# Two-layer cross-attention with image tokens over sixteen batch items

A Trainium2 kernel in Tile, and a series of changes to it. Each change is traced through the code, then its result is given.

The kernel runs 80 attention slots for each of two layers, one slot per batch item and group of four heads, and writes the projected result of the second layer with its residual. TensorE forms products from rounded operands and their remainders, ScalarE and VectorE evacuate PSUM and do the softmax work, GpSimd does elementwise SBUF work, and DMAs move keys and queries through DRAM scratch into the stacks `qs` and `ks`. Projections, key, value and closing steps are Python generators in `tasks`; `fill` resumes them between the parts of a slot by smallest due time under a cost budget, and `get` runs one to its end when its result is needed. Most SBUF buffers come from `buf`, whose first call on a tag, other than `wB`, `wD`, `vr` and `raw`, creates a fixed ring of tiles that later calls take in turn. Traced accesses order the instructions on a tile, so a ring slot is safe only if its last reader is traced before the next writer.

## The inputs

The reference program's inputs, by name, type and shape:

~~~text
x: float32 [16, 256, 320]
ctx_2048: float32 [16, 256, 512]
fside_S_0: float32 [256]
L0_xattn_Wq: float32 [320, 320]
L0_xattn_Wk: float32 [512, 320]
L0_xattn_Wv: float32 [512, 320]
L0_xattn_Wk_ip: float32 [512, 320]
L0_xattn_Wv_ip: float32 [512, 320]
L0_xattn_Wout: float32 [320, 320]
L0_xattn_bout: float32 [320]
L1_xattn_W_q: float32 [320, 320]
L1_xattn_W_k: float32 [512, 320]
L1_xattn_W_v: float32 [512, 320]
L1_xattn_W_k_ip: float32 [512, 320]
L1_xattn_W_v_ip: float32 [512, 320]
L1_xattn_W_out: float32 [320, 320]
L1_xattn_b_out: float32 [320]
~~~

## The kernel

This version passes the check below.

~~~python
from contextlib import ExitStack
import concourse.bass as bass
import concourse.tile as tile
from concourse import mybir
from concourse.masks import make_identity
from concourse._compat import with_exitstack
F32 = mybir.dt.float32
FR = mybir.dt.float32r
AF = mybir.ActivationFunctionType
ALU = mybir.AluOpType
AX = mybir.AxisListType
PSUM = bass.MemoryType.PSUM
DRAM = bass.MemoryType.DRAM
B = 16
S = 256
H = 20
HP = 24
D = 16
CP = 384
E = 512
T0 = 77
NIP = 4
BI = B * NIP
T1 = S - NIP
DUP = S // 2 - NIP
SCALE = 0.25
EPS2 = 1e-24
NG = H // 4
KS0 = 127
KS1 = 50
XROW = 48
SIZES = dict(RAW=2, KST=2, NP=4, NR=4, CTA=2, CTB=2, WB=4, M=2)
NS = B * NG
LEAD = 4
RATE = (3900, 3500)
PINNED = {getattr(mybir.EngineType, e) for e in ("PE",)}
BANKS = {"T": 2, "P": 1, "X": 3}
@with_exitstack
def xattn2(
    ctx: ExitStack,
    tc: tile.TileContext,
    xT_d: bass.AP,
    cT_d: bass.AP,
    cip_d: bass.AP,
    cipT_d: bass.AP,
    mk_d: bass.AP,
    wq0_d: bass.AP,
    wk0_d: bass.AP,
    wki0_d: bass.AP,
    wv0_d: bass.AP,
    wvi0_d: bass.AP,
    wo0_d: bass.AP,
    bo0_d: bass.AP,
    wq1_d: bass.AP,
    wk1_d: bass.AP,
    wki1_d: bass.AP,
    wv1_d: bass.AP,
    wvi1_d: bass.AP,
    wo1_d: bass.AP,
    bo1_d: bass.AP,
    ind0_d: bass.AP,
    tmask_d: bass.AP,
    bmask_d: bass.AP,
    kmask_d: bass.AP,
    out_d: bass.AP,
):
    nc = tc.nc
    f = lambda ap: ap.bitcast(F32)
    mm = nc.tensor.matmul
    def dma(out, in_):
        nc.sync.dma_start(*(f(ap) if ap.dtype == FR else ap for ap in (out, in_)))
    const = ctx.enter_context(tc.tile_pool(name="const", bufs=1))
    dram = ctx.enter_context(tc.tile_pool(name="dram", bufs=1, space=DRAM))
    ps = ctx.enter_context(tc.tile_pool(name="ps", bufs=2, space=PSUM))
    sb = ctx.enter_context(tc.tile_pool(name="sb", bufs=2))
    def bank(tag="X"):
        return ps.tile([128, 512], F32, tag=tag, name=tag, bufs=BANKS[tag])
    def scores():
        return ps.tile([128, 1024], F32, tag="S", name="S", bufs=1).rearrange("p (h t) -> p h t", h=4)
    words, slots = {"ctb": 1024, "cta": 1024, "raw": 512, "rawc": 512, "kb": 768, "si": 256, "mt": S, "mx": 2, "kst": 4 * S, "rs": 2 * S}, {}
    def buf(tag, shape, dtype=F32, bufs=1, name=None):
        if tag in ("wB", "wD", "vr", "raw"):
            return sb.tile(shape, dtype, tag=tag, name=name or tag, bufs=bufs)
        size = 1
        for d in shape[1:]:
            size *= d
        if tag not in slots:
            slots[tag] = [0, dtype] + [const_tile([128, max(size, words.get(tag, 0))], f"{tag}_{i}", dtype) for i in range(bufs)]
        n, kind, *ring = slots[tag]
        assert kind == dtype and len(ring) == bufs, tag
        slots[tag][0] += 1
        t = ring[n % bufs][: shape[0], :size]
        names = "abcd"[: len(shape) - 1]
        if len(names) > 1:
            t = t.rearrange(f"p ({' '.join(names)}) -> p {' '.join(names)}", **dict(zip(names, shape[1:])))
        return t
    def const_tile(shape, tag, dtype=F32):
        return const.tile(shape, dtype, tag=tag, name=tag)
    kd = [dram.tile([B // 2, 3, CP, 2, S], F32, name="kd0"), dram.tile([B, 3, CP, 1, S], F32, name="kd1")]
    vipd = dram.tile([BI, CP], F32, name="vipd")
    x1d = dram.tile([B, CP, S], F32, name="x1d")
    ident = const_tile([128, 128], "ident")
    make_identity(nc, ident)
    ident_r = const_tile([128, 128], "ident_r", FR)
    nc.scalar.copy(ident_r, ident)
    tmask = const_tile([128, 7], "tmask")
    dma(tmask, tmask_d)
    def halves(hi, lo, src):
        nc.scalar.copy(hi, src)
        nc.vector.tensor_sub(lo, src, f(hi))
    def in_turn(parts, wait, tag="raw"):
        ahead = []
        for src, hi, lo in list(parts) + [(None, None, None)]:
            if src is not None:
                raw = buf(tag, [128, 512], bufs=2)
                shape = src.shape
                raw = raw[:, : shape[1]] if len(shape) == 2 else raw.rearrange("p (k n) -> p k n", k=shape[1])
                dma(raw, src)
                ahead.append((hi, lo, raw))
            if len(ahead) > 1 or (src is None and ahead):
                halves(*ahead.pop(0))
            if wait:
                yield 0, wait
    def weights(w_d, tag, half=None, wait=0, raw="raw"):
        rows, n = w_d.shape
        kt = rows // 128
        w = buf(tag, [128, 2, kt, n], FR)
        yield from in_turn([(w_d[k * 128 : (k + 1) * 128], w[:, 0, k], w[:, 1, k]) for k in range(kt)], wait, raw)
        if half is not None:
            nc.vector.tensor_scalar_mul(w[:, 1, 2], f(w[:, 1, 2]), half)
        return lambda s, k, m=slice(None): w[:, s, k, m]
    def weights_by_column(w_d, wait=0, raw="raw"):
        parts = [buf("wB", [128, 2, 4, 128], FR, bufs=SIZES["WB"]) for m in range(3)]
        src = w_d.rearrange("(k p) n -> p k n", p=128)
        yield from in_turn([(src[:, :, m * 128 : (m + 1) * 128], w[:, 0], w[:, 1]) for m, w in enumerate(parts)], wait, raw)
        return lambda s, k, m: parts[m.start // 128][:, s, k]
    def weights_by_row(w_d, wait=0, raw="raw"):
        parts = [buf("wD", [128, 2, 2, 320], FR, bufs=2) for j in range(2)]
        yield from in_turn(
            [(w_d[k * 128 : k * 128 + 128], parts[k // 2][:, 0, k % 2], parts[k // 2][:, 1, k % 2]) for k in range(4)], wait, raw
        )
        return lambda s, k: parts[k // 2][:, s, k % 2]
    def now(gen):
        while True:
            try:
                next(gen)
            except StopIteration as e:
                return e.value
    def prod(out, lhs, rhs, kt):
        terms = [(k, a, b) for k in range(kt) for a, b in ((0, 0), (0, 1), (1, 0))]
        first = last = None
        for i, (k, a, b) in enumerate(terms):
            last = mm(out, lhs(a, k), rhs(b, k), start=i == 0, stop=i == len(terms) - 1)
            first = first or last
        return first, last
    def context(b, n, wait=0):
        tiles, parts = [], []
        for k in range(0, 4, 3 - n):
            src = cT_d[:, b * S : (b + n) * S].rearrange("(k p) t -> p k t", p=128)[:, k : k + 3 - n]
            ct = buf("cta" if n == 1 or k < 2 else "ctb", [128, 2, 512], FR, bufs=SIZES["CTA" if n == 1 or k < 2 else "CTB"], name="ct")
            split = lambda t: t.rearrange("p (k t) -> p k t", t=n * S)
            parts.append((src, split(ct[:, 0]), split(ct[:, 1])))
            tiles.append(ct)
        yield from in_turn(parts, wait, "rawc")
        if n == 2:
            return lambda s, k: tiles[k][:, s].rearrange("p (b t) -> p b t", b=2)
        return lambda s, k: tiles[k // 2][:, s, (k % 2) * S : (k % 2 + 1) * S]
    ct0 = {0: now(context(0, 2))}
    wk0 = now(weights(wk0_d, "wA"))
    wki0 = now(weights_by_column(wki0_d))
    qs = [const_tile([128, 4, S], f"qs{i}", FR) for i in range(SIZES["NR"])]
    ks = [const_tile([128, 4, S], f"ks{i}", FR) for i in range(SIZES["NR"])]
    ind0 = buf("raw", [128, 512], bufs=SIZES["RAW"], name="ind0")[:2, :S]
    dma(ind0, ind0_d)
    ind0r = buf("mt", [8, S], FR, name="ind0r")[:2]
    nc.scalar.copy(ind0r, ind0)
    for i in range(SIZES["NR"]):
        nc.gpsimd.memset(f(ks[i]), 0.0)
        nc.gpsimd.memset(f(qs[i]), 0.0)
        dma(ks[i][XROW + T0 : KS0], ind0r.unsqueeze(1).to_broadcast([2, 4, S]))
    V0W, V1W = 17, 22
    vr = [buf("vr", [128, 3, H * V0W + 16], bufs=3) for i in range(3)]
    vcols = lambda v, w: v[:, :, : H * w].rearrange("p t (h e) -> p t h e", e=w)
    for v in vr:
        nc.gpsimd.memset(v, 0.0)
        for t in range(2):
            nc.vector.tensor_scalar_add(
                vcols(v, V0W)[:, t, :, 16], vcols(v, V0W)[:, t, :, 16], tmask[:, t : t + 1]
            )
        nc.vector.memset(vcols(v, V0W)[:, 2, :, 16], 1.0)
    wq, wo, wv0, wvi0 = [now(weights(wq0_d, "wE", tmask[:, 3:4]))], [], [], []
    mk = const_tile([128, 8], "mk")
    dma(mk, mk_d)
    bo = const_tile([128, 2, 3], "bo")
    dma(bo[:, 0, :], bo0_d)
    dma(bo[:, 1, :], bo1_d)
    zone = const_tile([128, 32], "zone")
    nc.vector.memset(zone, 0.0)
    nc.vector.memset(zone[:, 21:22], 1.0)
    hsn = const_tile([128, 3, 8, 2, 16], "hsn")
    rn = const_tile([128, BI], "rn")
    kip = const_tile([128, 2, 3, BI], "kip", FR)
    bmask = const_tile([128, CP], "bmask")
    kmask = const_tile([128, 3, 32], "kmask")
    def keys_out(d, m, kst):
        rows = slice(m * 128, (m + 1) * 128)
        for r, s in ((slice(0, 2), 0), (slice(2, 3), 1)):
            n = r.stop - r.start
            dma(
                d[r, rows].rearrange("r p b t -> p r (b t)"),
                kst[:, s].rearrange("p b t -> p (b t)").unsqueeze(1).to_broadcast([128, n, kst.shape[2] * S]),
            )
    def keys0(c):
        if c not in ct0:
            ct0[c] = yield from context(2 * c, 2, 0.25)
        ct = ct0[c]
        for m in range(3):
            ms = slice(m * 128, (m + 1) * 128)
            kst = buf("kst", [128, 2, 2, S], FR, bufs=SIZES["KST"])
            for w, lo, hi, a, z in ((wk0, 0, 96, 0, T0), (wki0, T0 - 1, S, T0, S)):
                kp = bank()[:, : 2 * (hi - lo)].rearrange("p (b t) -> p b t", b=2)
                prod(kp, lambda s, k: w(s, k, ms), lambda s, k: ct(s, k)[:, :, lo:hi], 4)
                halves(kst[:, 0, :, a:z], kst[:, 1, :, a:z], kp[:, :, a - lo : z - lo])
                yield 1000 if a == 0 else 1800
            keys_out(kd[0][c], m, kst)
    def values0_(b):
        ct, i = ct0[b // 2], b % 2
        V = vr[(b + 2) % 3]
        for t, (w,), lo, sc in ((0, wv0, 0, tmask[:, 0:1]), (1, wvi0, 0, tmask[:, 1:2]), (2, wvi0, 128, 1.0)):
            vp = bank()[:, :320]
            prod(vp, lambda s, k: ct(s, k)[:, i, lo : lo + 128], lambda s, k: w(s, k), 4)
            nc.scalar.activation(
                vcols(V, V0W)[:, t, :, 0:16], vp.rearrange("p (h d) -> p h d", d=D), AF.Copy, scale=sc
            )
            yield 1600
        return V
    def tokens0(b):
        ct, i = ct0[b // 2], b % 2
        M = buf("M", [T0, 2, S], FR, bufs=SIZES["M"])
        nc.gpsimd.memset(f(M[:, :, :T0]), 0.0)
        gp = bank()
        lo = 64
        prod(gp[:T0, : S - lo], lambda s, k: ct(s, k)[:, i, :T0], lambda s, k: ct(s, k)[:, i, lo:S], 4)
        src = gp[:T0, T0 - lo : S - lo]
        nc.scalar.activation(M[:, 0, T0:], src, AF.Copy, scale=0.5)
        nc.vector.scalar_tensor_tensor(M[:, 1, T0:], src, 0.5, f(M[:, 0, T0:]), op0=ALU.mult, op1=ALU.subtract)
        yield 1300
        return M
    w1, v1t, gmt = {}, [], []
    def weights1():
        cipn = buf("rawc", [128, 512], bufs=2, name="cipn")[:BI]
        dma(cipn, cip_d)
        yield 0, 0.7
        sq = buf("rawc", [128, 512], bufs=2, name="sq")[:BI]
        nc.vector.tensor_mul(sq, cipn, cipn)
        nrm = rn[:BI, 0:1]
        nc.vector.tensor_reduce(nrm, sq, axis=AX.X, op=ALU.add)
        yield 0, 0.3
        nc.scalar.activation(nrm, nrm, AF.Sqrt)
        yield 0, 0.3
        nc.vector.tensor_scalar_max(nrm, nrm, 1e-12)
        nc.vector.reciprocal(nrm, nrm)
        dg = buf("rawc", [128, 512], bufs=2, name="dg")[:BI]
        nc.vector.memset(dg[:, BI : BI + 128], 1.0)
        nc.vector.tensor_scalar_mul(dg[:, :BI], ident[:BI, :BI], nrm)
        yield 0, 0.4
        rp = bank()
        mm(rp[:, :BI], dg[:, BI : BI + 128], dg[:, :BI], start=True, stop=True)
        nc.vector.tensor_copy(rn, rp[:, :BI])
        cip = w1["cip"] = buf("kst", [128, 2, 4, BI], FR, bufs=SIZES["KST"], name="cip")
        raw = buf("rawc", [128, 4, BI], bufs=2, name="cipT")
        dma(raw, cipT_d.rearrange("(k p) n -> p k n", p=128))
        yield 0, 0.6
        halves(cip[:, 0], cip[:, 1], raw)
        wki1 = yield from weights_by_column(wki1_d, 0.3, "rawc")
        for m in range(3):
            kp = bank()[:, :BI]
            prod(kp, lambda s, k: wki1(s, k, slice(m * 128, m * 128 + 128)), lambda s, k: cip[:, s, k], 4)
            halves(kip[:, 0, m], kip[:, 1, m], kp)
            yield 700
        w1["k"] = yield from weights(wk1_d, "wA", None, 0.3, "rawc")
    def weights6():
        cip = w1["cip"]
        w1["v"] = yield from weights(wv1_d, "wC", None, 0.3, "rawc")
        wvi1 = yield from weights_by_column(wvi1_d, 0.3, "rawc")
        vip = buf("rawc", [128, 512], bufs=2, name="vip")[:BI, :CP]
        for m in range(3):
            ms = slice(m * 128, m * 128 + 128)
            vp = bank()[:BI, :128]
            prod(vp, lambda s, k: cip[:, s, k], lambda s, k: wvi1(s, k, ms), 4)
            nc.vector.tensor_copy(vip[:, ms], vp)
            yield 500
        ind1 = buf("M", [2, 2, S], FR, bufs=SIZES["M"], name="ind")
        nc.scalar.activation(ind1, ident[:2, :2].unsqueeze(2).to_broadcast([2, 2, S]), AF.Copy, scale=-1.0)
        w1["ind"] = ind1
        dma(kmask, kmask_d.rearrange("(m p) c -> p m c", p=128))
        dma(vipd, vip)
        for i in range(2):
            v = buf("wD", [128, 2, 640], bufs=2, name="v1t")
            nc.gpsimd.memset(v, 0.0)
            nc.vector.memset(vcols(v, V1W)[:, 0, :, 16], 1.0)
            nc.vector.tensor_scalar_add(vcols(v, V1W)[:, 1, :, 16], vcols(v, V1W)[:, 1, :, 16], tmask[:, 2:3])
            v1t.append(v)
        yield 100
    def weights2():
        wq.append((yield from weights(wq1_d, "wE", tmask[:, 3:4], 0.3, "rawc")))
    def weights4(l):
        wo.append((yield from weights((wo0_d, wo1_d)[l], "wF", tmask[:, 4:5], (0.1, 0.3)[l], "rawc")))
    def weights5():
        wv0.append((yield from weights(wv0_d, "wC", None, 0.1, "rawc")))
        wvi0.append((yield from weights_by_row(wvi0_d, 0.1, "rawc")))
    def weights3():
        gm = buf("vr", [128, 3 * (H * V0W + 16)], FR, bufs=3, name="gm")
        gm = gm[:, : 7 * 128].rearrange("p (g n) -> p g n", n=128)
        nc.gpsimd.memset(f(gm), 0.0)
        gmt.append(gm)
        yield 0
        if len(gmt) == 2:
            one, two = [buf("rs", [128, 2 * S], bufs=2, name="one") for i in range(2)]
            w1["vb"], w1["mhalf"] = one[:, :CP], one[:, CP : CP + NG * 8]
            w1["pT"], w1["pip"] = two[:, :S], two[:, S:].rearrange("p (f c) -> p f c", c=32)
            dma(bmask, bmask_d)
            nc.vector.memset(w1["mhalf"], -0.5)
            nc.gpsimd.memset(w1["pip"], 0.0)
    ct1 = {}
    def keys1(b):
        ct = ct1[b] = yield from context(b, 1, 0.3)
        for m in range(3):
            ms = slice(m * 128, (m + 1) * 128)
            kst = buf("kst", [128, 2, 2, S], FR, bufs=SIZES["KST"]).rearrange("p s b t -> p (s b t)")
            kst = kst[:, : 2 * S].rearrange("p (s b t) -> p s b t", s=2, b=1)
            kp = bank()[:, :T1]
            prod(kp, lambda s, k: w1["k"](s, k, ms), lambda s, k: ct(s, k)[:, :T1], 4)
            halves(kst[:, 0, 0, :T1], kst[:, 1, 0, :T1], kp)
            nc.gpsimd.tensor_copy(kst[:, :, 0, T1:], f(kip[:, :, m, 4 * b : 4 * b + 4]))
            keys_out(kd[1][b], m, kst)
            yield 1700
    def tokens1(b):
        ct = ct1[b]
        V, G = v1t[b % 2], gmt[b % 2]
        vc = vcols(V, V1W)
        for t, lo, sc in ((0, 0, 1.0), (1, DUP, tmask[:, 2:3])):
            vp = bank()[:, :320]
            prod(vp, lambda s, k: ct(s, k)[:, lo : lo + 128], w1["v"], 4)
            nc.scalar.activation(vc[:, t, :, 0:16], vp.rearrange("p (h d) -> p h d", d=D), AF.Copy, scale=sc)
            yield 1600
        rnb = rn[:, 4 * b : 4 * b + 4].unsqueeze(1).to_broadcast([128, H, NIP])
        for t, lo in ((0, 0), (1, DUP)):
            g = bank()[:, :S]
            prod(g, lambda s, k: ct(s, k)[:, lo : lo + 128], ct, 4)
            ip = g[:, T1:S].unsqueeze(1).to_broadcast([128, H, NIP])
            if t == 0:
                nc.vector.tensor_mul(vc[:, 0, :, 17:21], ip, rnb)
                nc.scalar.copy(G[:, 0, :], g[:, 0:128])
                nc.scalar.copy(G[:, 1, 4:], g[:, 128:T1])
                nc.vector.tensor_sub(G[:, 4, :], g[:, 0:128], f(G[:, 0, :]))
            else:
                tm = tmask[:, 2:3]
                nc.vector.scalar_tensor_tensor(vc[:, 1, :, 17:21], ip, tm, rnb, op0=ALU.mult, op1=ALU.mult)
                nc.scalar.activation(G[:, 2, :], g[:, 0:128], AF.Copy, scale=tm)
                nc.scalar.activation(G[:, 3, 4:], g[:, 128:T1], AF.Copy, scale=tm)
                nc.vector.scalar_tensor_tensor(
                    G[:, 5, :], g[:, 0:128], tm, f(G[:, 2, :]), op0=ALU.mult, op1=ALU.subtract
                )
                nc.vector.tensor_scalar_mul(G[:, 5, :], f(G[:, 5, :]), 2.0)
                nc.vector.scalar_tensor_tensor(
                    G[:, 6, 4:], g[:, 128:T1], tm, f(G[:, 3, 4:]), op0=ALU.mult, op1=ALU.subtract
                )
            yield 1500
        return V, G
    def image1(b):
        kb = buf("kb", [128, 2, 3, 32, NIP], FR)
        for s in range(2):
            nc.vector.tensor_mul(
                kb[:, s],
                f(kip[:, s, :, 4 * b : 4 * b + 4]).unsqueeze(2).to_broadcast([128, 3, 32, NIP]),
                kmask.unsqueeze(3).to_broadcast([128, 3, 32, NIP]),
            )
        return kb.rearrange("p s m c n -> p s m (c n)")
    def split(src, neg, eng, tag):
        hl = buf(tag, [128, 5, S], FR)
        nc.scalar.copy(hl[:, 0:3], src)
        eng.tensor_sub(hl[:, 3:5], src[:, 0:2], f(hl[:, 0:2]))
        nc.vector.scalar_tensor_tensor(
            hl[:, 2], f(hl[:, 2]), neg, src[:, 2], op0=ALU.mult, op1=ALU.add
        )
        return hl
    def project(l, w, a, evac):
        terms = [(s, k, t) for k in range(2) for s, t in ((0, k), (0, 3 + k), (1, k))] + [(0, 2, 2), (1, 2, 2)]
        for m in range(3):
            pp = bank()[:, :S]
            for i, (s, k, t) in enumerate(terms):
                mm(pp, w(s, k, slice(m * 128, (m + 1) * 128)), a[:, t], start=i == 0, stop=i == len(terms) - 1)
            evac(m, pp)
            yield 900
    def queries(l, a):
        qh = buf("q", [128, 2, 3, S], FR)
        def evac(m, pp):
            nc.scalar.copy(qh[:, 0, m], pp)
            nc.vector.tensor_sub(qh[:, 1, m], pp, f(qh[:, 0, m]))
        yield from project(l, wq[l], a, evac)
        qd = dram.tile([3, CP, S], F32, tag=f"qd{l}", name=f"qd{l}", bufs=2)
        for r, s in ((0, 0), (1, 1), (2, 0)):
            dma(qd[r].rearrange("(m p) t -> p m t", p=128), qh[:, s])
        return qh, qd
    def stack_rows(d):
        return d.rearrange("r (d h) t -> (r d) h t", h=HP)
    def load(src, tag):
        x = buf(tag, [128, 3, S])
        dma(x, src.rearrange("(k p) t -> p k t", p=128))
        return x
    def queries0(b):
        x = load(xT_d[b], "xq")
        yield 0, 0.6
        xs = split(x, tmask[:, 5:6], nc.gpsimd, "hq")
        yield 0, 0.6
        return (yield from queries(0, xs))
    def semantic0(b):
        qh, qd = get("q0", b)
        NT = 96
        kt = buf("kb", [128, 3, 2, NT], FR, name="kt")
        for s, r in ((0, 0), (1, 2)):
            dma(kt[:, :, s], kd[0][b // 2, r].rearrange("(m p) b t -> p m b t", p=128)[:, :, b % 2, :NT])
        yield 0, 0.8
        mh = get("m0t", b)
        tps = []
        for t in range(2):
            sf = bank()
            for k in range(3):
                qt = lambda h: qh[:, h, k, t * 128 : (t + 1) * 128]
                for h in range(2):
                    both = kt[:, k].rearrange("p s n -> p (s n)")
                    mm(sf[:, : 2 * NT], qt(h), both, start=k + h == 0, stop=k + h == 3)
            sp = buf("sp", [128, T0], bufs=2)
            nc.scalar.copy(sp, sf[:, NT : NT + T0])
            nc.vector.tensor_add(sp, sp, sf[:, :T0])
            mz = buf("mx", [128, 2], bufs=2)
            mx, zs = mz[:, 0:1], mz[:, 1:2]
            nc.vector.tensor_reduce(mx, sp, axis=AX.X, op=ALU.max)
            nc.vector.tensor_scalar_mul(mx, mx, -SCALE)
            tps.append((sp, mx, sp, zs))
            yield 1000, (0, 0.3)[t]
        for sp, mx, tp, zs in tps:
            nc.scalar.activation(tp, sp, AF.Exp, bias=mx, scale=SCALE, accum_out=zs)
        yield 0, 0.3
        for sp, mx, tp, zs in tps:
            nc.vector.reciprocal(zs, zs)
            nc.vector.tensor_scalar_mul(tp, tp, zs)
        yield 0, 0.4
        tpp = bank()
        for t in range(2):
            nc.tensor.transpose(tpp[:T0, t * 128 : (t + 1) * 128], tps[t][2], ident)
        tph = buf("tph", [T0, 2, S], FR, bufs=2)
        nc.scalar.copy(tph[:, 0], tpp[:T0, :S])
        nc.vector.tensor_sub(tph[:, 1], tpp[:T0, :S], f(tph[:, 0]))
        yield 500, 0.7, 5 * b - 6.5
        rs = buf("rs", [128, 2, S], bufs=2)
        rp = bank().rearrange("p (t q) -> p t q", t=2)
        for t in range(2):
            mm(rp[:, t], mh[:, 0, t * 128 : (t + 1) * 128], tph[:, 1], start=True, stop=False)
            mm(rp[:, t], mh[:, 1, t * 128 : (t + 1) * 128], tph[:, 0], start=False, stop=True)
        nc.scalar.activation(rs, rp, AF.Exp, scale=SCALE)
        yield 500
        return qd, tph, rs, mh
    QK, P, W, R = {}, {}, {}, {}
    def stacks0(k):
        b, g = divmod(k, NG)
        Q, K = QK[k] = qs[k % SIZES["NR"]], ks[k % SIZES["NR"]]
        qd, (_, tph, _, mh) = get("q0", b)[1], get("s0", b)
        hs = slice(4 * g, 4 * g + 4)
        dma(K[0:XROW], stack_rows(kd[0][b // 2][:, :, b % 2])[:, hs])
        dma(Q[0:XROW], stack_rows(qd)[:, hs])
        if g < SIZES["NR"]:
            dma(Q[XROW : XROW + T0], tph[:, 0:1].to_broadcast([T0, 4, S]))
            dma(K[XROW : XROW + T0, :, T0:], mh[:, 0:1, T0:].to_broadcast([T0, 4, S - T0]))
    def stacks1(k):
        b, g = divmod(k - NS, NG)
        n = 2 * SIZES["NR"]
        i = ((NS - SIZES["NR"]) % SIZES["NR"]) * 2 + (k - NS) % n
        Q, K = QK[k] = [x[i // 2 % SIZES["NR"]][:, 2 * (i % 2) : 2 * (i % 2) + 2] for x in (qs, ks)]
        get("k1", b)
        qd = get("o1", b)[0]
        for u in range(2):
            rows = slice(64 * u, 64 * u + XROW)
            hs = slice(4 * g + u, 4 * g + u + 3, 2)
            if k - NS < n:
                dma(K[64 * u + XROW : 64 * u + KS1], w1["ind"])
            dma(K[rows], stack_rows(kd[1][b][:, :, 0])[:, hs])
            dma(Q[rows], stack_rows(qd)[:, hs])
    maxes = {}
    def score0(k, t):
        Q, K = QK[k]
        if t == 0:
            maxes[k] = buf("mn", [128, 2, 4, 2], FR, bufs=2)
        mn = maxes[k]
        sp = scores()
        for h in range(4):
            mm(sp[:, h], Q[: XROW + T0, h, t * 128 : (t + 1) * 128], K[: XROW + T0, h], start=True, stop=True)
        nc.vector.tensor_reduce(mn[:, t, :, 0], sp[:, :, :T0], axis=AX.X, op=ALU.max)
        nc.vector.tensor_reduce(mn[:, t, :, 1], sp[:, :, T0:], axis=AX.X, op=ALU.max)
    def maxima0(k):
        Q, mn = QK[k][0], maxes[k]
        mp = bank()
        for t in range(2):
            mm(mp[:8, t * 128 : (t + 1) * 128], mn[:, t].rearrange("p h a -> p (h a)"), ident_r, start=True, stop=True)
        mt = buf("mt", [8, S], FR)
        nc.scalar.copy(mt, mp[:8, :S])
        for h in range(4):
            nc.scalar.dma_start(f(Q[XROW + T0 : KS0, h]), f(mt[2 * h : 2 * h + 2]))
    def turned0(k, t):
        rs = get("s0", k // NG)[2]
        Q, K = QK[k]
        for p in range(2):
            if t == 0:
                P[k, p] = buf("P", [128, 2, 2, S], bufs=SIZES["NP"])
        st = [bank("T").rearrange("p (h t) -> p h t", h=2) for p in range(2)]
        for p in range(2):
            for j in range(2):
                mm(st[p][:, j], K[:KS0, 2 * p + j, t * 128 : (t + 1) * 128], Q[:KS0, 2 * p + j], start=True, stop=True)
        for p in range(2):
            pt = P[k, p][:, t]
            nc.scalar.activation(pt, st[p], AF.Exp, scale=SCALE)
            nc.gpsimd.tensor_mul(pt, pt, rs[:, t : t + 1].to_broadcast([128, 2, S]))
    def attend0(k):
        b, g = divmod(k, NG)
        v, pv = get("v0", b), bank("P")
        for vt in range(3):
            values0(k, pv, v, vt)
        settle0(b, g, pv)
    def slot0(k):
        if k > 0:
            yield lambda: maxima(k + 1)
        yield lambda: ahead(k + 2, 0)
        yield lambda: turned0(k, 0)
        yield 0.2
        if k > 0:
            yield lambda: attend0(k - 1)
        yield lambda: ahead(k + 2, 1)
        yield lambda: turned0(k, 1)
        yield lambda: stacks(k + LEAD)
        yield 0.6
        yield 1.0
    def values0(k, pv, v, vt):
        t, o = ((0, 0), (0, S), (1, S))[vt]
        for s in range(4):
            h = V0W * (4 * (k % NG) + s)
            mm(
                pv[32 * s : 32 * s + 32, o : o + S],
                v[:, vt, h : h + 32],
                P[k, s // 2][:, t, s % 2],
                start=vt < 2,
                stop=vt != 1,
            )
    def settle0(b, g, pv):
        hn = hsn
        nt = buf("nt", [128, 2, 8, 32], bufs=2)
        nc.vector.transpose(nt.rearrange("p a f c -> p (a f c)"), pv)
        rz = buf("rz", [128, 2, 8], bufs=2)
        nc.vector.reciprocal(rz, nt[:, :, :, 16])
        nc.vector.tensor_mul(rz[:, 1], rz[:, 1], mk)
        tmp = buf("tmp", [128, 2, 8, 16], bufs=2)
        nc.vector.tensor_mul(tmp, nt[:, :, :, 0:16], rz.unsqueeze(3).to_broadcast([128, 2, 8, 16]))
        nc.gpsimd.tensor_add(hn[:, g // 2, :, g % 2], tmp[:, 0], tmp[:, 1])
        if g == NG - 1:
            nc.gpsimd.tensor_copy(hn[:, 2, :, 1], hn[:, 2, :, 0])
            later(0.45, lambda: gather(0, b))
    def gather(l, b):
        n = l * B + b - 1
        while n >= 0 and ("taken", n) not in results:
            step((f"c{n // B}", n % B))
        hT = buf("hT", [128, 3, S])
        for p in range(3):
            nc.vector.transpose(hT[:, p], hsn[:, p].rearrange("p f r d -> p (f r d)"))
        results["gathered", l, b] = hT
        return hT
    def finish(l, b, hT, resid, extra=None):
        if extra is not None:
            yield from extra(hT)
        if l:
            yield 0, 0.2
        hh = split(hT, tmask[:, 6:7], nc.vector, "ho")
        results["taken", l * B + b] = True
        yield 0, 0.5
        y = resid
        def evac(m, pp):
            nc.vector.scalar_tensor_tensor(
                y[:, m], pp, bo[:, l, m : m + 1], resid[:, m], op0=ALU.add, op1=ALU.add
            )
        yield from project(l, wo[l], hh, evac)
        return y
    def both1(k, t):
        a = k + 2 < 2 * NS and QK[k + 2]
        c = NS <= k < 2 * NS and QK[k]
        if a:
            if t == 0:
                maxes[k + 2] = buf("mn", [128, 4, 4], FR, bufs=2)[:, :2]
            sp = scores()
        if c:
            st = [bank("T").rearrange("p (h t) -> p h t", h=2) for u in range(2)]
            lo = (0, DUP)[t]
            for j in range(2):
                for u in range(2):
                    rows = slice(64 * u, 64 * u + KS1)
                    mm(st[u][:, j], c[1][rows, j, lo : lo + 128], c[0][rows, j], start=True, stop=True)
        if a:
            for j in range(2):
                for u in range(2):
                    rows = slice(64 * u, 64 * u + XROW)
                    mm(sp[:, 2 * u + j], a[0][rows, j, t * 128 : (t + 1) * 128], a[1][rows, j], start=True, stop=True)
            nc.vector.tensor_reduce(maxes[k + 2][:, t], sp[:, :, :T1], axis=AX.X, op=ALU.max)
        if c:
            for u in range(2):
                if t == 0:
                    P[k, u] = buf("P", [128, 2, 2, S], bufs=SIZES["NP"])
                nc.scalar.activation(P[k, u][:, t], st[u], AF.Exp, scale=SCALE)
    def maxima1(k):
        Q, mn = QK[k][0], maxes[k]
        mp = bank()
        for t in range(2):
            mm(mp[:4, t * 128 : (t + 1) * 128], mn[:, t], ident_r, start=True, stop=True)
        mt = buf("mt", [8, S], FR)[:4].unsqueeze(1)
        nc.scalar.copy(mt[:, 0], mp[:4, :S])
        for u in range(2):
            nc.scalar.dma_start(
                f(Q[64 * u + XROW : 64 * u + KS1]), f(mt[2 * u : 2 * u + 2].to_broadcast([2, 2, S]))
            )
    def rounded1(k, u):
        R[k, u] = buf("ctb", [128, 2, 2, S], FR, bufs=SIZES["CTB"], name="ph")
        W[k, u] = buf("wB", [128, 2, 2, S], bufs=SIZES["WB"], name="wt")
        nc.scalar.activation(R[k, u], P[k, u], AF.Copy, scale=0.5)
        nc.gpsimd.tensor_sub(W[k, u], P[k, u], f(R[k, u]))
    blocks = (((0, 0), (2, 1), (4, 0), (5, 1)), ((1, 0), (3, 1), (6, 1)))
    def norm1(k, u, n):
        gm = get("t1", k // NG - B)[1]
        yp = bank().rearrange("p (h t) -> p h t", h=2)
        for i, (gb, kt) in enumerate(blocks[n]):
            mm(yp, gm[:, gb], R[k, u][:, kt], start=i == 0, stop=i == len(blocks[n]) - 1)
        nc.vector.tensor_mul(W[k, u][:, n], yp, W[k, u][:, n])
    def attend1(k):
        b, g = divmod(k - NS, NG)
        v, pv = get("t1", b)[0], bank("P")
        for n in range(2):
            for s in range(4):
                h = V1W * (4 * g + s)
                mm(pv[32 * s : 32 * s + 32, :S], v[:, n, h : h + 32], P[k, s % 2][:, n, s // 2], start=n == 0, stop=False)
        for n in range(2):
            for s in range(4):
                mm(pv[32 * s : 32 * s + 32, :S], zone, W[k, s % 2][:, n, s // 2], start=False, stop=n == 1)
        settle1(b, g, pv)
    def slot1(k):
        last = k - 1 if k > NS else None
        mine = k < 2 * NS
        if k == NS:
            yield lambda: maxima(k + 1)
        yield lambda: both1(k, 0)
        if last:
            yield lambda: norm1(last, 0, 0)
        yield 0.33
        if last:
            yield lambda: norm1(last, 0, 1)
        yield lambda: both1(k, 1)
        if mine:
            yield lambda: rounded1(k, 0)
        yield lambda: stacks(k + LEAD)
        if last:
            yield lambda: norm1(last, 1, 0)
        yield 0.67
        if last:
            yield lambda: norm1(last, 1, 1)
        if mine:
            yield lambda: rounded1(k, 1)
        yield lambda: maxima(k + 2)
        yield 1.0
        if last:
            yield lambda: attend1(last)
        elif k == NS:
            yield lambda: attend0(k - 1)
    norms = {}
    def settle1(b, g, pv):
        hn = hsn
        if g == 0:
            norms[b] = buf("tmp", [128, NG, 8, 6], bufs=2, name="n1")
        nt = norms[b]
        na = buf("nt", [128, 2, 8, 32], bufs=2, name="na")[:, 0]
        nc.vector.transpose(na.rearrange("p f c -> p (f c)"), pv[:, :S])
        nc.gpsimd.tensor_copy(nt[:, g], na[:, :, 16:22])
        rz = buf("rz", [128, 2, 8], bufs=2)[:, 0]
        nc.vector.reciprocal(rz, na[:, :, 16])
        nc.vector.tensor_mul(
            hn[:, g // 2, :, g % 2], na[:, :, 0:16], rz.unsqueeze(2).to_broadcast([128, 8, 16])
        )
        if g == NG - 1:
            nc.gpsimd.tensor_copy(hn[:, 2, :, 1], hn[:, 2, :, 0])
            later(0.4, lambda: gather(1, b))
    def image_softmax(b):
        nt, si = norms[b], get("o1", b)[1]
        pool = nc.gpsimd
        small = lambda n, t: buf(t, [128, NG, 8] + ([n] if n > 1 else []))
        u = small(1, "u")
        pool.tensor_mul(u, nt[:, :, :, 0], nt[:, :, :, 0])
        yield 0, 0.2
        nc.vector.scalar_tensor_tensor(u, u, EPS2 / 4, nt[:, :, :, 5], op0=ALU.mult, op1=ALU.max)
        yield 0, 0.2
        r = small(1, "r")
        pool.tensor_tensor(r, u, w1["mhalf"].rearrange("p (f s) -> p f s", f=NG), op=ALU.pow)
        b4 = lambda t: t.unsqueeze(3).to_broadcast([128, NG, 8, NIP])
        a = small(NIP, "a")
        pool.tensor_mul(a, nt[:, :, :, 1:5], b4(r))
        by_group = lambda t: t[:, :, : NG * NIP].rearrange("p f (g n) -> p g f n", n=NIP)
        pool.tensor_add(a, a, by_group(si))
        yield 0, 1.0
        m4 = small(1, "m4")
        nc.vector.tensor_reduce(m4, a, axis=AX.X, op=ALU.max)
        yield 0, 0.2
        pool.tensor_sub(a, a, b4(m4))
        yield 0, 0.4
        nc.scalar.activation(a, a, AF.Exp, scale=SCALE)
        yield 0, 0.15
        z4 = small(1, "z4")
        nc.vector.tensor_reduce(z4, a, axis=AX.X, op=ALU.add)
        nc.vector.reciprocal(z4, z4)
        yield 0, 0.2
        pool.tensor_mul(z4, z4, mk.unsqueeze(1).to_broadcast([128, NG, 8]))
        pi = w1["pip"]
        pool.tensor_mul(by_group(pi), a, b4(z4))
        vb = w1["vb"]
        dma(vb, vipd[NIP * b : NIP * (b + 1)].unsqueeze(0).to_broadcast([32, NIP, CP]))
        yield 0, 0.5
        pT = w1["pT"]
        nc.vector.transpose(pT, pi.rearrange("p f c -> p (f c)"))
        nc.vector.tensor_mul(vb, vb, bmask)
        return pT, vb
    def close1(b):
        hT, (pT, bd) = results["gathered", 1, b], get("i1", b)
        def extra(hT):
            for p in range(3):
                ip = bank()[:, :S]
                mm(ip, bd[:, p * 128 : (p + 1) * 128], pT, start=True, stop=True)
                nc.vector.tensor_add(hT[:, p], hT[:, p], ip)
                yield 430
        y = yield from finish(1, b, hT, load(x1d[b], "xc"), extra)
        dma(out_d[b].rearrange("(k p) t -> p k t", p=128), y)
    def close0(b):
        x1 = yield from finish(0, b, results["gathered", 0, b], load(xT_d[b], "xc"))
        dma(x1d[b].rearrange("(k p) t -> p k t", p=128), x1)
    def open1(b):
        x = load(x1d[b], "xq")
        yield 0, 0.6
        xs = split(x, tmask[:, 5:6], nc.gpsimd, "hq")
        yield 0, 0.6
        qh, qd = yield from queries(1, xs)
        kb = image1(b)
        yield 0, 0.2
        sp = bank()[:, :S]
        prod(sp, lambda s, k: kb[:, s, k], lambda s, k: qh[:, s, k], 3)
        si = buf("si", [128, 8, 32], bufs=3)
        nc.vector.transpose(si.rearrange("p f c -> p (f c)"), sp)
        yield 1000
        return qd, si
    results, tasks, clock = {}, {}, [-9.0]
    def task(key, due, make, *needs, at=-99.0):
        tasks[key] = [due, make, needs, at]
    def ready(key, now):
        _, _, needs, at = tasks[key]
        return at <= now and all(n in results for n in needs)
    def step(key):
        t = tasks[key]
        if callable(t[1]):
            for n in t[2]:
                get(*n)
            t[1] = t[1]()
        try:
            cost = next(t[1])
            if isinstance(cost, tuple):
                cost, t[3] = cost[0], max(clock[0] + cost[1], *cost[2:], -99)
            return cost
        except StopIteration as e:
            results[key] = e.value
            del tasks[key]
            return 0
    def get(*key):
        while key not in results:
            step(key)
        return results[key]
    for c in range(B // 2):
        task(("k0", c), 10 * c - 10, lambda c=c: keys0(c), *((("v0", 2 * c - 1), ("m0t", 2 * c - 1), ("w4", 0)) if c else ()))
    for b in range(B):
        task(("m0t", b), (5 * b - 8, 5 * b - 10.6)[b % 2], lambda b=b: tokens0(b), ("k0", b // 2), at=5 * b - 10)
        task(("v0", b), (5 * b - 6.5, 5 * b - 9.5)[b % 2], lambda b=b: values0_(b), ("k0", b // 2), ("w5",), at=5 * b - 9.4)
        task(("q0", b), 5 * b - (9.5, 7.5)[b % 2], lambda b=b: queries0(b), *([("s0", b - 1)] if b else []))
        task(("s0", b), 5 * b - 7, lambda b=b: semantic0(b), ("q0", b), ("m0t", b), at=5 * b - 11.3)
        task(("c0", b), 5 * b + 9, lambda b=b: close0(b), ("gathered", 0, b), ("w4", 0), at=5 * b + 6.2)
        n = NS + 5 * b
        task(("k1", b), n - 4.5, lambda b=b: keys1(b), ("w2",), *([("t1", b - 1)] if b else []), *([("w4", 1)] if b > 1 else []))
        task(("t1", b), n + 0.6, lambda b=b: tokens1(b), ("k1", b), ("w3", b % 2), at=n - 3.9)
        task(("o1", b), n - 4.5, lambda b=b: open1(b), ("w1",), ("w2",), ("c0", b), *([("o1", b - 1)] if b else []), at=n - 7)
        task(("i1", b), n + 4, lambda b=b: image_softmax(b), ("gathered", 1, b), ("taken", B + b - 1), at=n + 5.9)
        task(("c1", b), n + 9.5, lambda b=b: close1(b), ("i1", b), ("w4", 1), at=n + 8.2)
    task(("w1",), NS - 16, weights1, ("k0", B // 2 - 1))
    task(("w6",), NS - 11, weights6, ("w1",), *[(x, c) for c in range(B) for x in ("v0", "m0t")])
    task(("w2",), NS - 9, weights2, ("q0", B - 1), ("w6",))
    for i in range(2):
        task(("w3", i), NS + 0.5, weights3, at=NS - 4 + 5 * i)
    task(("w4", 0), -8.9, lambda: weights4(0), ("w5",))
    task(("w4", 1), NS + 5, lambda: weights4(1), ("c0", B - 1), ("k1", 1))
    task(("w5",), -9, weights5)
    spent, delayed = [0.0], []
    def later(slots, make):
        delayed.append((clock[0] + slots, make))
    def tick(at):
        clock[0] = at
        for x in sorted(delayed, key=lambda x: x[0]):
            if x[0] <= at:
                delayed.remove(x)
                x[1]()
    def fill(now, share):
        tick(now)
        spent[0] = max(spent[0] - share * RATE[now >= NS], -RATE[0])
        while True:
            left = [k for k in tasks if ready(k, now)]
            if not left:
                break
            key = min(left, key=lambda k: tasks[k][0])
            if spent[0] >= 0:
                break
            spent[0] += step(key)
    def stacks(k):
        if 0 <= k < 2 * NS:
            (stacks0 if k < NS else stacks1)(k)
    def ahead(k, t):
        if k < NS:
            score0(k, t)
        else:
            both1(k - 2, t)
    def maxima(k):
        if k < 2 * NS:
            (maxima0 if k < NS else maxima1)(k)
    with tc.manual_schedule(engines=PINNED):
        for k in range(LEAD):
            stacks(k)
        for k in (0, 1):
            for t in range(2):
                score0(k, t)
            maxima0(k)
        for k in range(2 * NS + 1):
            done = 0.0
            clock[0] = k
            for part in (slot0 if k < NS else slot1)(k):
                if callable(part):
                    part()
                else:
                    fill(k + part, part - done)
                    done = part
        tick(2 * NS + 9)
        for key in sorted(tasks, key=lambda k: tasks[k][0]):
            get(*key)
_ORDER = [
    "xT", "cT", "cip", "cipT", "mk",
    "wq0", "wk0", "wki0", "wv0", "wvi0", "wo0", "bo0",
    "wq1", "wk1", "wki1", "wv1", "wvi1", "wo1", "bo1",
    "ind0", "tmask", "bmask", "kmask",
]
def _layout(np, inputs):
    a = {k: np.asarray(v) for k, v in inputs.items()}
    x, c = a["x"], a["ctx_2048"]
    def cols_dh(w):
        w = w.reshape(w.shape[0], H, D).transpose(0, 2, 1)
        return np.pad(w, ((0, 0), (0, 0), (0, HP - H))).reshape(w.shape[0], CP)
    def twice(w, axis):
        return np.concatenate([w, np.take(w, range(256, 320), axis)], axis)
    def by_slot(w):
        w = w.reshape(NG, 4, D, -1)
        w = np.concatenate([w, w[-1:]])
        return w.reshape(3, 2, 4, D, -1).transpose(0, 2, 1, 3, 4).reshape(CP, -1)
    def bias(v):
        return twice(v, 0).reshape(3, 128).T
    p = np.arange(128)
    t = np.arange(S)
    o = {
        "xT": twice(x.transpose(0, 2, 1), 1),
        "cT": c.transpose(2, 0, 1).reshape(E, B * S),
        "cip": c[:, T1:].reshape(B * NIP, E),
        "cipT": c[:, T1:].reshape(B * NIP, E).T,
        "mk": np.tile(a["fside_S_0"].reshape(8, 32).T, (4, 1)),
    }
    for l, n in enumerate(("L0_xattn_W", "L1_xattn_W_")):
        o[f"wq{l}"] = twice(cols_dh(a[n + "q"]), 0)
        o[f"wk{l}"] = cols_dh(a[n + "k"])
        o[f"wv{l}"] = a[n + "v"]
        o[f"wki{l}"] = cols_dh(a[n + "k_ip"])
        o[f"wvi{l}"] = a[n + "v_ip"]
        o[f"wo{l}"] = twice(by_slot(a[n + "out"]), 1)
        o[f"bo{l}"] = bias(a["L0_xattn_bout" if l == 0 else "L1_xattn_b_out"])
    o["wvi1"] = by_slot(a["L1_xattn_W_v_ip"].T).T
    o["ind0"] = -np.stack([t < T0, t >= T0]).astype(np.float32)
    even = p % 32 < 16
    o["tmask"] = np.stack(
        [p < T0, p >= T0, p >= NIP, p < 64, even, -1.0 * (p >= 64), -1.0 * ~even], axis=1
    ).astype(np.float32)
    h, slot, g = np.arange(CP)[:, None] % HP, np.arange(32)[None] // 8, np.arange(32)[None] % 8
    o["kmask"] = (h == 4 * g + slot).astype(np.float32)
    r = np.arange(CP)
    group = np.minimum(2 * (r // 128) + (r % 32) // 16, NG - 1)
    o["bmask"] = (
        (p[:, None] // 32 == (r % 128)[None] // 32) & ((p[:, None] % 32) // 4 == group[None])
    ).astype(np.float32)
    return [np.ascontiguousarray(o[k], dtype=np.float32) for k in _ORDER]
def kernel(**inputs):
    import numpy as _np
    import concourse.bacc as _bacc
    from concourse.bass_utils import run_bass_kernel_spmd as _run
    nc = _bacc.Bacc("TRN2", target_bir_lowering=False, num_devices=1)
    arrays, args = {}, []
    for name, a in zip(_ORDER, _layout(_np, inputs)):
        arrays[f"in_{name}_dram"] = a
        args.append(nc.dram_tensor(f"in_{name}_dram", a.shape, F32, kind="ExternalInput").ap())
    args.append(nc.dram_tensor("out_0_dram", (B, CP, S), F32, kind="ExternalOutput").ap())
    with tile.TileContext(nc, schedule_with_timeline_sim=True, auto_bufs=True) as tc:
        xattn2(tc, *args)
    r = _run(nc, [arrays], core_ids=[0])
    got = r.results[0]["out_0_dram"]
    return _np.ascontiguousarray(got[:, :320].transpose(0, 2, 1))
~~~

## The check

Each version is built for the chip and then run in the instruction-level simulator with its race detector on. The run must end, and the outputs must be finite and agree with the reference within bounds. A version can fail by a data race (a PSUM bank conflict among them), a semaphore race, a deadlock, NaN or inf, wrong values, a read of memory that it has not written, or a refusal by the build. The simulator fills memory that was never written with NaN and refuses most reads of bytes that still belong to an earlier tile. Tile gives a tile its slot at its first write; tiles of one tag take their slots in the order in which the code first writes them, while other ready work may be reordered; a deadlock over slots is found when the kernel is built.

## Change 1, to the kernel above

~~~diff
--- before.py
+++ after.py
@@ -253,7 +253,7 @@
         yield 0, 0.7
         sq = buf("rawc", [128, 512], bufs=2, name="sq")[:BI]
         nc.vector.tensor_mul(sq, cipn, cipn)
-        nrm = rn[:BI, 0:1]
+        nrm = buf("mx", [128, 1], bufs=2, name="nrm")[:BI]
         nc.vector.tensor_reduce(nrm, sq, axis=AX.X, op=ALU.add)
         yield 0, 0.3
         nc.scalar.activation(nrm, nrm, AF.Sqrt)
@@ -267,7 +267,7 @@
         rp = bank()
         mm(rp[:, :BI], dg[:, BI : BI + 128], dg[:, :BI], start=True, stop=True)
         nc.vector.tensor_copy(rn, rp[:, :BI])
-        cip = w1["cip"] = buf("kst", [128, 2, 4, BI], FR, bufs=SIZES["KST"], name="cip")
+        cip = buf("ctb", [128, 2, 4, BI], FR, bufs=SIZES["CTB"], name="cip")
         raw = buf("rawc", [128, 4, BI], bufs=2, name="cipT")
         dma(raw, cipT_d.rearrange("(k p) n -> p k n", p=128))
         yield 0, 0.6
@@ -279,8 +279,6 @@
             halves(kip[:, 0, m], kip[:, 1, m], kp)
             yield 700
         w1["k"] = yield from weights(wk1_d, "wA", None, 0.3, "rawc")
-    def weights6():
-        cip = w1["cip"]
         w1["v"] = yield from weights(wv1_d, "wC", None, 0.3, "rawc")
         wvi1 = yield from weights_by_column(wvi1_d, 0.3, "rawc")
         vip = buf("rawc", [128, 512], bufs=2, name="vip")[:BI, :CP]
@@ -528,17 +526,18 @@
             values0(k, pv, v, vt)
         settle0(b, g, pv)
     def slot0(k):
-        if k > 0:
-            yield lambda: maxima(k + 1)
         yield lambda: ahead(k + 2, 0)
         yield lambda: turned0(k, 0)
         yield 0.2
         if k > 0:
-            yield lambda: attend0(k - 1)
+            yield lambda: maxima(k + 1)
         yield lambda: ahead(k + 2, 1)
         yield lambda: turned0(k, 1)
         yield lambda: stacks(k + LEAD)
-        yield 0.6
+        if k > 0:
+            yield lambda: attend0(k - 1)
+        yield 0.5
+        yield 0.75
         yield 1.0
     def values0(k, pv, v, vt):
         t, o = ((0, 0), (0, S), (1, S))[vt]
@@ -791,14 +790,14 @@
         task(("s0", b), 5 * b - 7, lambda b=b: semantic0(b), ("q0", b), ("m0t", b), at=5 * b - 11.3)
         task(("c0", b), 5 * b + 9, lambda b=b: close0(b), ("gathered", 0, b), ("w4", 0), at=5 * b + 6.2)
         n = NS + 5 * b
+        before = [("k0", c) for c in range(B // 2)] + [(x, c) for c in range(B) for x in ("v0", "m0t")]
         task(("k1", b), n - 4.5, lambda b=b: keys1(b), ("w2",), *([("t1", b - 1)] if b else []), *([("w4", 1)] if b > 1 else []))
         task(("t1", b), n + 0.6, lambda b=b: tokens1(b), ("k1", b), ("w3", b % 2), at=n - 3.9)
         task(("o1", b), n - 4.5, lambda b=b: open1(b), ("w1",), ("w2",), ("c0", b), *([("o1", b - 1)] if b else []), at=n - 7)
         task(("i1", b), n + 4, lambda b=b: image_softmax(b), ("gathered", 1, b), ("taken", B + b - 1), at=n + 5.9)
         task(("c1", b), n + 9.5, lambda b=b: close1(b), ("i1", b), ("w4", 1), at=n + 8.2)
-    task(("w1",), NS - 16, weights1, ("k0", B // 2 - 1))
-    task(("w6",), NS - 11, weights6, ("w1",), *[(x, c) for c in range(B) for x in ("v0", "m0t")])
-    task(("w2",), NS - 9, weights2, ("q0", B - 1), ("w6",))
+    task(("w1",), NS - 5, weights1, *before)
+    task(("w2",), NS - 5, weights2, ("q0", B - 1), ("w1",))
     for i in range(2):
         task(("w3", i), NS + 0.5, weights3, at=NS - 4 + 5 * i)
     task(("w4", 0), -8.9, lambda: weights4(0), ("w5",))
~~~

The change merges `weights6` into a later `weights1`, moves `nrm` to `mx` and `cip` to `ctb`, and reorders `slot0` so that `maxima` and `attend0` come later. Two things are to be checked: whether `nrm` and the `mz` pairs of `semantic0` never hold one `mx` slot while both are live, and whether `cip` in `ctb` is read for the last time before `rounded1` retakes its slot.

`w1` now waits for everything in `before`, including `("v0", 15)`, which may not start before 65.6. `nrm` is requested 0.7 after the first step of `w1`, so after `stacks(70)` in slot 66, where `get("s0", b)` ends `semantic0` of item 14. The request and the reduce fall in the `fill` at 67.0, the square root at 67.5 and the scaling of `dg` at 68.0. Item 15 needs `("q0", 15)`, whose two waits of 0.6 follow slot 66; its `semantic0` starts at 68.0 and waits another 0.8 before its first `mz`. The two uses are disjoint.

Eight contexts make 16 requests on `ctb`, so `cip` takes slot 0. `stacks(80)` in slot 76 calls `get("k1", b)`, which needs `w2` and so ends `weights1`, with its last product on `cip`. `rounded1` first runs in slot 80.

In `slot0`, `P[k-1, p]` and `P[k, p]` fill the four `P` slots, and `attend0(k - 1)` is traced before `turned0(k + 1, 0)` retakes two. `maxima(k + 1)` still precedes `turned0(k + 1, 0)`, and `ahead(k + 2, 0)`, now traced before it, takes the `mn` slot of stack k, which `maxima(k)` has already read.

Verdict: it passes the check.

Result: the version passed the check.

## Change 2, on top of change 1

This one passes the check and is taken as given; later changes start from it.

~~~diff
--- before.py
+++ after.py
@@ -77,7 +77,7 @@
         return ps.tile([128, 512], F32, tag=tag, name=tag, bufs=BANKS[tag])
     def scores():
         return ps.tile([128, 1024], F32, tag="S", name="S", bufs=1).rearrange("p (h t) -> p h t", h=4)
-    words, slots = {"ctb": 1024, "cta": 1024, "raw": 512, "rawc": 512, "kb": 768, "si": 256, "mt": S, "mx": 2, "kst": 4 * S, "rs": 2 * S}, {}
+    words, slots = {"ctb": 1024, "cta": 1024, "raw": 512, "rawc": 512, "kb": 768, "si": 256, "mt": S, "mx": 2, "rs": 2 * S}, {}
     def buf(tag, shape, dtype=F32, bufs=1, name=None):
         if tag in ("wB", "wD", "vr", "raw"):
             return sb.tile(shape, dtype, tag=tag, name=name or tag, bufs=bufs)
~~~

## Change 3, on top of change 2

~~~diff
--- before.py
+++ after.py
@@ -267,7 +267,7 @@
         rp = bank()
         mm(rp[:, :BI], dg[:, BI : BI + 128], dg[:, :BI], start=True, stop=True)
         nc.vector.tensor_copy(rn, rp[:, :BI])
-        cip = buf("ctb", [128, 2, 4, BI], FR, bufs=SIZES["CTB"], name="cip")
+        cip = w1["cip"] = buf("kst", [128, 2, 4, BI], FR, bufs=SIZES["KST"], name="cip")
         raw = buf("rawc", [128, 4, BI], bufs=2, name="cipT")
         dma(raw, cipT_d.rearrange("(k p) n -> p k n", p=128))
         yield 0, 0.6
~~~

The change moves `cip` from the `ctb` ring to the `kst` ring and records it in `w1["cip"]`. Two things are to be checked: whether no `keys0` or `keys1` call retakes the `kst` slot of `cip` before its last product in `weights1`, and whether the `kst` tiles, no longer sized by `words`, are wide enough for every shape requested of them.

Only `keys0`, `keys1` and now `cip` request `kst`. `w1` needs `before`, which lists all eight `("k0", c)`, so the 24 requests of `keys0` and the reads of those tiles by `keys_out` are traced first, and `cip` takes slot 0. Each `("k1", b)` needs `("w2",)`, and `w2` needs `("w1",)`. `step` calls `get` on the needs before it creates a generator, so a `keys1` forced from `stacks1` also ends `weights1` first. Its last read of `cip` is the third `prod(vp, ...)`, before it returns; no request falls in between. The entry `w1["cip"]` has no reader.

The first request, by `keys0(0)`, makes both `kst` tiles 2 · 2 · 256 = 1024 columns wide. `cip` needs 2 · 4 · 64 = 512, and `keys1` asks for 1024 again. Dtype `FR` and two buffers agree in all calls, so the assertion in `buf` holds. On `ctb`, `rounded1(k, u)` now starts at slot u, and it retakes that slot only after `norm1(last, u, 1)` has been traced.

Verdict: it passes the check.

Result: the version passed the check.

## Change 4, on top of change 2

~~~diff
--- before.py
+++ after.py
@@ -253,7 +253,7 @@
         yield 0, 0.7
         sq = buf("rawc", [128, 512], bufs=2, name="sq")[:BI]
         nc.vector.tensor_mul(sq, cipn, cipn)
-        nrm = buf("mx", [128, 1], bufs=2, name="nrm")[:BI]
+        nrm = rn[:BI, 0:1]
         nc.vector.tensor_reduce(nrm, sq, axis=AX.X, op=ALU.add)
         yield 0, 0.3
         nc.scalar.activation(nrm, nrm, AF.Sqrt)
~~~

The change puts `nrm` in `weights1` back into the first column of `rn`, leaving the `mx` ring to `semantic0` alone. Two things are to be checked: whether `dg` has read `nrm` before `tensor_copy` overwrites `rn` with the broadcast norms, and whether each `mz` pair of `semantic0` keeps its `mx` slot from the maximum to the final scaling of `tp`.

`nrm` is `rn[:BI, 0:1]`. The reduce, the square root, `tensor_scalar_max` and `reciprocal` write it, and `nc.vector.tensor_scalar_mul(dg[:, :BI], ident[:BI, :BI], nrm)` reads it last. `nc.vector.tensor_copy(rn, rp[:, :BI])` is traced one yield later, and its input `rp` is a product of that `dg`, so the overwrite cannot precede the read. The Trainium skill, in "VectorE: DVE Perf Modes", says that the drain alone does not protect a read after a write on one engine; here the tracked accesses supply the wait. The other reader of `rn`, `tokens1`, needs `("k1", b)`, hence `w2`, hence a finished `w1`, so nothing touches column 0 during the yields.

The `mx` ring then has one user. Each `semantic0` takes slot 0 for t = 0 and slot 1 for t = 1. `("s0", b)` needs `("q0", b)`, which needs `("s0", b - 1)`, so the next pair is requested only after the previous generator has returned, past its `nc.vector.tensor_scalar_mul(tp, tp, zs)`. Both pairs keep their slots.

Verdict: it passes the check.

Result: the version passed the check.
